# A change to a kernel

A Trainium2 kernel in raw Bass for eight cores. Each change is traced through the code before it is run; then its result is given, and at the end why.

## The inputs

From the reference program:

~~~python
kernel_name = 'mk_seq_preln_d1_jaxref_1024_c8040d'
def setup_inputs(seed: int = 0):
    np.random.seed(seed)
    _w = jnp.asarray
    def _L0_attn_setup():
        import jax, jax.numpy as jnp
        import numpy as np
        HEAD = 8
        BLOCK = 64
        D_MODEL = 1024
        key = jax.random.key(seed)
        ks = jax.random.split(key, 9)
        d = D_MODEL
        s = 0.02
        return {'src': jax.random.normal(ks[0], (4, 4096, d), dtype=jnp.float32), 'Wq': jax.random.normal(ks[1], (d, d), dtype=jnp.float32) * s, 'bq': jax.random.normal(ks[2], (d,), dtype=jnp.float32) * s, 'Wk': jax.random.normal(ks[3], (d, d), dtype=jnp.float32) * s, 'bk': jax.random.normal(ks[4], (d,), dtype=jnp.float32) * s, 'Wv': jax.random.normal(ks[5], (d, d), dtype=jnp.float32) * s, 'bv': jax.random.normal(ks[6], (d,), dtype=jnp.float32) * s, 'Wo': jax.random.normal(ks[7], (d, d), dtype=jnp.float32) * s, 'bo': jax.random.normal(ks[8], (d,), dtype=jnp.float32) * s}
    _L0_attn_in = _L0_attn_setup()
    def _L0_ffn_setup():
        import jax, jax.numpy as jnp
        import numpy as np
        import math
        BETA = 0.9
        THRESHOLD = 1.0
        NUM_STEPS = 5
        ALPHA = 2.0
        @jax.custom_vjp
        def spike_fn(u):
            return (u > 0).astype(u.dtype)
        def _spike_fwd(u):
            return (spike_fn(u), u)
        def _spike_bwd(u, g):
            s = jnp.pi / 2.0 * ALPHA * u
            return (g * (ALPHA / 2.0) / (1.0 + s * s),)
        spike_fn.defvjp(_spike_fwd, _spike_bwd)
        key = jax.random.key(seed)
        k1, k2, k3 = jax.random.split(key, 3)
        n_embd = 1024
        x = jax.random.normal(k1, (4, 2048, n_embd), dtype=jnp.float32)
        W_fc = jax.random.normal(k2, (4 * n_embd, n_embd), dtype=jnp.float32) / math.sqrt(n_embd)
        W_proj = jax.random.normal(k3, (n_embd, 4 * n_embd), dtype=jnp.float32) / math.sqrt(4 * n_embd)
        return {'x': x, 'W_fc': W_fc, 'W_proj': W_proj}
    _L0_ffn_in = _L0_ffn_setup()
    _d = {
        "L0_attn_src": _L0_attn_in["src"],
        "L0_attn_Wq": _L0_attn_in["Wq"],
        "L0_attn_bq": _L0_attn_in["bq"],
        "L0_attn_Wk": _L0_attn_in["Wk"],
        "L0_attn_bk": _L0_attn_in["bk"],
        "L0_attn_Wv": _L0_attn_in["Wv"],
        "L0_attn_bv": _L0_attn_in["bv"],
        "L0_attn_Wo": _L0_attn_in["Wo"],
        "L0_attn_bo": _L0_attn_in["bo"],
        "L0_ffn_W_fc": _L0_ffn_in["W_fc"],
        "L0_ffn_W_proj": _L0_ffn_in["W_proj"],
    }
    _x0 = _d["L0_attn_src"]
    _d["L0_attn_src"] = jax.random.normal(jax.random.fold_in(jax.random.key(seed), 1), (8, 2048, 1024), dtype=_x0.dtype)
    del _x0
    return _d
~~~

## The kernel

This version passes the check below.

~~~python
from contextlib import ExitStack
import numpy as np
import concourse.bass as bass
import concourse.mybir as mybir
from concourse.bass_utils import run_bass_kernel_spmd
F32 = mybir.dt.float32
BF16 = mybir.dt.bfloat16
ALU = mybir.AluOpType
AX = mybir.AxisListType
ACT = mybir.ActivationFunctionType
T = 2048
D = 1024
F = 4096
DKS = float(128 ** (-0.5))
EPS = 1e-5
BETA = 0.9
THRESHOLD = 1.0
NUM_STEPS = 5
def spikes(y):
    f = np.float32
    mem, total = f(0.0), 0
    for _ in range(NUM_STEPS):
        reset = f(THRESHOLD) if mem - f(THRESHOLD) > 0 else f(0.0)
        mem = f(f(f(BETA) * mem) + y) - reset
        total += bool(mem - f(THRESHOLD) > 0)
    return total
def spike_levels():
    levels = []
    for k in range(1, NUM_STEPS + 1):
        lo, hi = np.float32(0.0), np.float32(4.0)
        while np.nextafter(lo, hi) < hi:
            mid = np.float32((np.float64(lo) + np.float64(hi)) / 2)
            if spikes(mid) >= k:
                hi = mid
            else:
                lo = mid
        levels.append(float(lo))
    return levels
def qkv_keys(p):
    keys = []
    for h in range(8):
        keys += [("q", p, h), ("k", p, h)]
    return keys + [("v", p, tt, half) for half in range(2) for tt in range(4)]
EARLY_UP = 21
def block_keys(b):
    return qkv_keys(b + 1) if b < 3 else [("up", 0, fc) for fc in range(EARLY_UP)]
def main_order():
    keys = []
    for b in range(-1, 4):
        keys += block_keys(b)
        if b >= 0:
            keys += [("o", b, tt, half) for tt in range(4) for half in range(2)]
    keys += [("up", 0, fc) for fc in range(EARLY_UP, 32)]
    for t in range(1, 4):
        keys += [("up", t, fc) for fc in range(32)]
    return {k: n for n, k in enumerate(keys)}
def ln_unit(b, s, first):
    if b <= 2 and s >= first and (s - first) % 4 == 0 and (s - first) // 4 < 4:
        return 4 * (b + 2) + (s - first) // 4
    return None
LN_STATS, LN_RSTD, LN_SCALE, LN_TURN = 2, 3, 4, 6
def turn_order():
    keys = [("x", i) for i in range(4)]
    for b in range(-1, 4):
        for s in range(len(block_keys(b))):
            if (i := ln_unit(b, s, LN_TURN)) is not None:
                keys.append(("x", i))
            if b >= 0 and s % 2 == 1 and 3 <= s <= 17:
                keys.append(("pt", b, (s - 3) // 2))
    keys += [("x", i) for i in range(20, 32)]
    return {k: n for n, k in enumerate(keys)}
def build_nc():
    nc = bass.Bass("TRN2", target_bir_lowering=False)
    x_h = nc.dram_tensor("x", [T, D], F32, kind="ExternalInput").ap()
    wq_h = nc.dram_tensor("Wq", [8, 128, 1024], F32, kind="ExternalInput").ap()
    wk_h = nc.dram_tensor("Wk", [8, 128, 1024], F32, kind="ExternalInput").ap()
    wv_h = nc.dram_tensor("Wv", [2, 128, 4096], F32, kind="ExternalInput").ap()
    wo_h = nc.dram_tensor("Wo", [128, 8192], F32, kind="ExternalInput").ap()
    bias_h = nc.dram_tensor("bqkv", [128, 24], F32, kind="ExternalInput").ap()
    bo_h = nc.dram_tensor("bo", [D], F32, kind="ExternalInput").ap()
    w1_h = nc.dram_tensor("Wfc", [8, 128, 4096], F32, kind="ExternalInput").ap()
    w2_h = nc.dram_tensor("Wpr", [8, 128, 4096], F32, kind="ExternalInput").ap()
    out_h = nc.dram_tensor("out", [T, D], F32, kind="ExternalOutput").ap()
    x2_h = nc.dram_tensor("x2", [T, D], F32, kind="Internal").ap()
    ctx = ExitStack()
    e = ctx.enter_context
    base = (nc.sbuf_base + 63) // 64 * 64
    def at(name, offset, cols, dtype):
        return nc.alloc_sbuf_tensor_at(name, [128, cols], dtype, offset=base + offset)
    W1A, WQ, WK, WV, WO = 0, 49152, 65536, 81920, 98304
    WORK = 114688
    wq_sb = at("wq_sb", WQ, 8192, BF16)
    wk_sb = at("wk_sb", WK, 8192, BF16)
    wv_sb = at("wv_sb", WV, 8192, BF16)
    wo_sb = at("wo_sb", WO, 8192, BF16)
    xnt = [at(f"xnt_{i}", WORK + 8192 * i, 4096, BF16) for i in range(2)]
    q_sb = at("q_sb", WORK + 16384, 4096, BF16)
    k_sb = at("k_sb", WORK + 24576, 4096, BF16)
    V_AT, ATTN_AT = WORK + 32768, WORK + 40960
    v_sb = at("v_sb", V_AT, 4096, BF16)
    attn_sb = at("attn_sb", ATTN_AT, 4096, BF16)
    p_sb = [at(f"p_sb_{i}", WORK + 57344 + 512 * i, 256, BF16) for i in range(8)]
    bo_sb = at("bo_sb", WORK + 61440, 1024, F32)
    h_sb = [at(f"h_sb_{i}", WORK + 1024 * i, 512, BF16) for i in range(32)]
    xn2t = [at("xn2t_0", WORK + 49152, 4096, BF16), at("xn2t_1", WORK + 57344, 4096, BF16)]
    w1_at = [W1A + 8192 * i for i in range(6)] + [WQ, WQ + 8192]
    w2_at = [WK, WK + 8192, WV, WV + 8192, V_AT, ATTN_AT, WO, WO + 8192]
    w1_sb = [at(f"w1_sb_{i}", a, 4096, BF16) for i, a in enumerate(w1_at)]
    w2_sb = [at(f"w2_sb_{i}", a, 4096, BF16) for i, a in enumerate(w2_at)]
    xl = [at(f"xl_{i}", WORK + 65536 + 4096 * i, 1024, F32) for i in range(2)]
    xr = [at(f"xr_{i}", WORK + 73728 + 4096 * i, 1024, F32) for i in range(4)]
    xn = [at(f"xn_{i}", WORK + 90112 + 2048 * i, 1024, BF16) for i in range(2)]
    e_sb = [at(f"e_sb_{i}", WORK + 94208 + 1024 * i, 256, F32) for i in range(2)]
    pt_sb = [at(f"pt_sb_{i}", WORK + 96256 + 512 * i, 256, BF16) for i in range(2)]
    acc_sb = at("acc_sb", WORK + 94208, 1024, BF16)
    SMALL = WORK + 97280
    ident = at("ident", SMALL, 128, BF16)
    bias_sb = at("bias_sb", SMALL + 256, 24, F32)
    bqs_sb = at("bqs_sb", SMALL + 352, 8, F32)
    eps_sb = at("eps_sb", SMALL + 384, 1, F32)
    stat = [at(f"stat_{i}", SMALL + 416 + 64 * i, 12, F32) for i in range(2)]
    mv = [at(f"mv_{i}", SMALL + 544 + 32 * i, 2, F32) for i in range(2)]
    lnv = [at(f"lnv_{i}", SMALL + 608 + 32 * i, 1, F32) for i in range(2)]
    rstd = [at(f"rstd_{i}", SMALL + 672 + 32 * i, 1, F32) for i in range(2)]
    nmax = at("nmax", SMALL + 736, 4, F32)
    ssum = at("ssum", SMALL + 768, 4, F32)
    rsum = at("rsum", SMALL + 800, 4, F32)
    ps_m = [e(nc.psum_tensor(f"ps_m{i}", [128, 512], F32)) for i in range(3)]
    ps_t = e(nc.psum_tensor("ps_t", [128, 1024], BF16))
    ps_y = [e(nc.psum_tensor(f"ps_y{i}", [128, 1024], F32)) for i in range(2)]
    ps_s = [ps_y[0][:, 0:512], ps_y[0][:, 512:1024]]
    ps_v = ps_y[1]
    def sem(name):
        return e(nc.semaphore(name))
    ld_xr = [sem(f"ld_xr{i}") for i in range(4)]
    ld_xl = [sem(f"ld_xl{i}") for i in range(2)]
    ld_bias, ld_bo, ld_wo = sem("ld_bias"), sem("ld_bo"), sem("ld_wo")
    ld_wq = [sem(f"ld_wq{i}") for i in range(8)]
    ld_wk = [sem(f"ld_wk{i}") for i in range(8)]
    ld_wv = [sem(f"ld_wv{i}") for i in range(2)]
    ld_w1 = [sem(f"ld_w1{i}") for i in range(8)]
    ld_w2 = [sem(f"ld_w2{i}") for i in range(8)]
    st_x2 = [sem(f"st_x2{i}") for i in range(4)]
    st_out = [sem(f"st_out{i}") for i in range(4)]
    st_last = sem("st_last")
    full_m = [sem(f"full_m{i}") for i in range(3)]
    free_m = [sem(f"free_m{i}") for i in range(3)]
    full_t, free_t = sem("full_t"), sem("free_t")
    full_s, free_s = sem("full_s"), sem("free_s")
    full_v, free_v = sem("full_v"), sem("free_v")
    full_y, free_y = sem("full_y"), sem("free_y")
    ac_ln, ac_rstd, ac_exp = sem("ac_ln"), sem("ac_rstd"), sem("ac_exp")
    ve_var, ve_xn, ve_p, ve_sq = sem("ve_var"), sem("ve_xn"), sem("ve_p"), sem("ve_sq")
    ve_bqs, ve_eps, ve_out = sem("ve_bqs"), sem("ve_eps"), sem("ve_out")
    ve_c = sem("ve_c")
    gp_id = sem("gp_id")
    main_no = main_order()
    turn_no = turn_order()
    levels = spike_levels()
    def bank(key):
        return ps_m[main_no[key] % 3]
    def filled(key):
        return full_m[main_no[key] % 3], main_no[key] // 3 + 1
    def emptied(key):
        return free_m[main_no[key] % 3], main_no[key] // 3 + 1
    def ln_source(i):
        if i < 4:
            return xr[i], (ld_xr[i], 16)
        return xl[i % 2], (ld_xl[i % 2], 16 * ((i - 4) // 2 + 1))
    def ln_target(i):
        return xnt[i // 4 % 2] if i < 16 else xn2t[i // 4 % 2]
    def tensor_program(E):
        def turn_free(key):
            if turn_no[key] > 0:
                E.wait_ge(free_t, turn_no[key])
        def turn_x(i):
            E.wait_ge(ve_xn, i + 1)
            if i == 0:
                E.wait_ge(gp_id, 2)
            turn_free(("x", i))
            for c in range(8):
                m = E.transpose(ps_t[:, c * 128:(c + 1) * 128],
                                xn[i % 2][:, c * 128:(c + 1) * 128], ident[:])
            m.then_inc(full_t, 1)
        def main_free(key):
            if main_no[key] >= 3:
                E.wait_ge(free_m[main_no[key] % 3], main_no[key] // 3)
        def q_or_k(key):
            kind, p, h = key
            w_sb, loaded = (wq_sb, ld_wq) if kind == "q" else (wk_sb, ld_wk)
            if h == 0 and kind == "q":
                E.wait_ge(free_t, turn_no[("x", 4 * p + 3)] + 1)
            if p == 0:
                E.wait_ge(loaded[h], 16)
            main_free(key)
            for c in range(8):
                k0 = h * 1024 + c * 128
                m = E.matmul(bank(key)[:], w_sb[:, k0:k0 + 128],
                             xnt[p % 2][:, c * 512:(c + 1) * 512],
                             start=(c == 0), stop=(c == 7))
            m.then_inc(filled(key)[0], 1)
        def v_group(key):
            _, p, tt, half = key
            if p == 0:
                E.wait_ge(ld_wv[half], 16)
            main_free(key)
            for c in range(8):
                k0 = half * 4096 + c * 512
                m = E.matmul(bank(key)[:],
                             xnt[p % 2][:, c * 512 + tt * 128:c * 512 + (tt + 1) * 128],
                             wv_sb[:, k0:k0 + 512], start=(c == 0), stop=(c == 7))
            m.then_inc(filled(key)[0], 1)
        def o_group(key):
            _, p, tt, half = key
            if tt == 0 and half == 0:
                E.wait_ge(free_v, 8 * p + 8)
                if p == 0:
                    E.wait_ge(ld_wo, 16)
            main_free(key)
            for h in range(8):
                k0 = h * 1024 + half * 512
                m = E.matmul(bank(key)[:], attn_sb[:, h * 512 + tt * 128:h * 512 + (tt + 1) * 128],
                             wo_sb[:, k0:k0 + 512], start=(h == 0), stop=(h == 7))
            m.then_inc(filled(key)[0], 1)
        def up_group(key):
            _, t, fc = key
            if fc == 0:
                E.wait_ge(free_t, turn_no[("x", 16 + 4 * t + 3)] + 1)
            if t == 0 and fc % 4 == 0:
                E.wait_ge(ld_w1[fc // 4], 16)
            main_free(key)
            for c in range(8):
                k0 = (fc % 4) * 1024 + c * 128
                m = E.matmul(bank(key)[:], w1_sb[fc // 4][:, k0:k0 + 128],
                             xn2t[t % 2][:, c * 512:(c + 1) * 512],
                             start=(c == 0), stop=(c == 7))
            m.then_inc(filled(key)[0], 1)
        def main(key):
            if key[0] in "qk":
                q_or_k(key)
            elif key[0] == "v":
                v_group(key)
            elif key[0] == "o":
                o_group(key)
            else:
                up_group(key)
        def scores(p, h):
            n = 8 * p + h
            E.wait_ge(*emptied(("q", p, h)))
            E.wait_ge(*emptied(("k", p, h)))
            if n >= 2:
                E.wait_ge(free_s, n - 1)
            for bl in range(8):
                m = E.matmul(
                    ps_s[n % 2][(bl // 4) * 64:(bl // 4) * 64 + 64,
                                (bl % 4) * 64:(bl % 4) * 64 + 64],
                    q_sb[:, h * 512 + bl * 64:h * 512 + (bl + 1) * 64],
                    k_sb[:, h * 512 + bl * 64:h * 512 + (bl + 1) * 64],
                    start=True, stop=True)
            m.then_inc(full_s, 1)
        def turn_p(p, h):
            E.wait_ge(ve_p, 8 * p + h + 1)
            turn_free(("pt", p, h))
            for i in range(2):
                m = E.transpose(ps_t[:, i * 128:(i + 1) * 128],
                                p_sb[h][:, i * 128:(i + 1) * 128], ident[:])
            m.then_inc(full_t, 1)
        def values(p, h):
            n = 8 * p + h
            E.wait_ge(free_t, turn_no[("pt", p, h)] + 1)
            if h % 4 == 0:
                E.wait_ge(*emptied(("v", p, 3, h // 4)))
            if n > 0:
                E.wait_ge(free_v, n)
            for bl in range(8):
                kb = (bl % 2) * 64
                p0 = (bl % 4) // 2 * 128 + (bl // 4) * 64
                o0 = (bl % 2) * 512 + (bl // 2) * 64
                v0 = (bl // 2) * 1024 + h * 128
                m = E.matmul(ps_v[:, o0:o0 + 64], v_sb[kb:kb + 64, v0:v0 + 128],
                             pt_sb[h % 2][kb:kb + 64, p0:p0 + 64], start=True, stop=True)
            m.then_inc(full_v, 1)
        def y_free(t, tt):
            n = 4 * t + tt
            if n == 0:
                E.wait_ge(free_s, 32)
            elif n == 1:
                E.wait_ge(free_v, 32)
            else:
                E.wait_ge(free_y, n - 1)
        def down_step(t, tt, fc, half):
            if tt == 0 and half == 0:
                E.wait_ge(ve_sq, 32 * t + fc + 1)
                if t == 0 and fc % 4 == 0:
                    E.wait_ge(ld_w2[fc // 4], 16)
            k0 = (fc % 4) * 1024 + half * 512
            return E.matmul(ps_y[tt % 2][:, half * 512:(half + 1) * 512],
                            h_sb[fc][:, tt * 128:(tt + 1) * 128],
                            w2_sb[fc // 4][:, k0:k0 + 512], start=(fc == 0), stop=(fc == 31))
        for i in range(4):
            turn_x(i)
        for b in range(-1, 4):
            for s, key in enumerate(block_keys(b)):
                if (i := ln_unit(b, s, LN_TURN)) is not None:
                    turn_x(i)
                if b >= 0 and s % 2 == 0 and s < 16:
                    scores(b, s // 2)
                if b >= 0 and s % 2 == 1 and 3 <= s <= 17:
                    turn_p(b, (s - 3) // 2)
                if b >= 0 and s % 2 == 1 and 5 <= s <= 19:
                    values(b, (s - 5) // 2)
                main(key)
            if b >= 0:
                for tt in range(4):
                    for half in range(2):
                        main(("o", b, tt, half))
        for fc in range(EARLY_UP, 32):
            main(("up", 0, fc))
        for t in range(4):
            if t > 0:
                for fc in range(32):
                    main(("up", t, fc))
            for tt in range(4):
                y_free(t, tt)
                if t == 3 and tt == 3:
                    for half in range(2):
                        for fc in range(32):
                            m = down_step(t, tt, fc, half)
                        m.then_inc(full_y, 1)
                    continue
                for fc in range(32):
                    if t < 3 and tt in (1, 2) and fc % 16 == 0:
                        turn_x(16 + 4 * (t + 1) + 2 * (tt - 1) + fc // 16)
                    for half in range(2):
                        m = down_step(t, tt, fc, half)
                m.then_inc(full_y, 1)
    def scalar_program(E):
        def ln_rstd(i):
            E.wait_ge(ve_var, i + 1)
            if i == 0:
                E.wait_ge(ve_eps, 1)
            E.activation(lnv[i % 2][:], mv[i % 2][:, 1:2], ACT.Ln,
                         bias=eps_sb[:, 0:1]).then_inc(ac_ln, 1)
            E.wait_ge(ac_ln, i + 1)
            E.activation(rstd[i % 2][:], lnv[i % 2][:], ACT.Exp, scale=-0.5).then_inc(ac_rstd, 1)
        def turn_copy(i):
            E.wait_ge(full_t, turn_no[("x", i)] + 1)
            dst = ln_target(i)[:].rearrange("p (c t) -> p c t", c=8)
            E.copy(dst[:, :, (i % 4) * 128:(i % 4 + 1) * 128],
                   ps_t[:].rearrange("p (c t) -> p c t", c=8)).then_inc(free_t, 1)
        def main(key):
            E.wait_ge(*filled(key))
            if key[0] == "q":
                h = key[2]
                if key == ("q", 0, 0):
                    E.wait_ge(ve_bqs, 1)
                    E.wait_ge(ld_bias, 16)
                m = E.activation(q_sb[:, h * 512:(h + 1) * 512], bank(key)[:], ACT.Identity,
                                 bias=bqs_sb[:, h:h + 1], scale=DKS)
            elif key[0] == "k":
                h = key[2]
                m = E.activation(k_sb[:, h * 512:(h + 1) * 512], bank(key)[:], ACT.Identity,
                                 bias=bias_sb[:, 8 + h:9 + h])
            else:
                m = E.activation(h_sb[key[2]][:], bank(key)[:], ACT.Relu)
            m.then_inc(emptied(key)[0], 1)
        def exps(p, h):
            n = 8 * p + h
            E.wait_ge(free_s, n + 1)
            E.activation(e_sb[n % 2][:], e_sb[n % 2][:], ACT.Exp).then_inc(ac_exp, 1)
        def store_x2(p, tt):
            for half in range(2):
                E.wait_ge(*emptied(("o", p, tt, half)))
            j = 4 * p + tt
            E.dma_start(out=x2_h[j * 128:(j + 1) * 128, :], in_=xr[tt][:]).then_inc(st_x2[tt], 16)
        def value_copy(p, h):
            E.wait_ge(full_v, 8 * p + h + 1)
            src = bass.AP(ps_v[:].tensor, 0, [[1024, 128], [512, 2], [64, 4], [1, 64]])
            dst = bass.AP(attn_sb[:].tensor, h * 512, [[4096, 128], [64, 2], [128, 4], [1, 64]])
            E.activation(dst, src, ACT.Identity,
                         bias=bias_sb[:, 16 + h:17 + h]).then_inc(free_v, 1)
        E.dma_start(out=bias_sb[:], in_=bias_h).then_inc(ld_bias, 16)
        ln_rstd(0)
        ln_rstd(1)
        turn_copy(0)
        ln_rstd(2)
        turn_copy(1)
        ln_rstd(3)
        turn_copy(2)
        turn_copy(3)
        for b in range(-1, 4):
            for s, key in enumerate(block_keys(b)):
                if (i := ln_unit(b, s, LN_TURN)) is not None:
                    turn_copy(i)
                if b >= 0 and s % 2 == 1 and 5 <= s <= 19:
                    value_copy(b, (s - 5) // 2)
                if key[0] != "v":
                    main(key)
                if b >= 0 and s % 2 == 0 and s < 16:
                    exps(b, s // 2)
                if (i := ln_unit(b, s, LN_RSTD)) is not None:
                    ln_rstd(i)
            if b >= 0:
                for tt in range(4):
                    store_x2(b, tt)
        for fc in range(EARLY_UP, 32):
            main(("up", 0, fc))
        for t in range(4):
            if t > 0:
                for fc in range(32):
                    main(("up", t, fc))
            if t < 3:
                i = 20 + 4 * t
                ln_rstd(i)
                ln_rstd(i + 1)
                turn_copy(i)
                ln_rstd(i + 2)
                turn_copy(i + 1)
                ln_rstd(i + 3)
                turn_copy(i + 2)
                turn_copy(i + 3)
    def vector_program(E):
        steps = 0
        def chained(instruction):
            nonlocal steps
            steps += 1
            instruction.then_inc(ve_c, 1)
            return steps
        def ln_stats(i):
            src, loaded = ln_source(i)
            E.wait_ge(*loaded)
            chained(E.bn_stats(stat[i % 2][:, 0:6], src[:, 0:512]))
            n = chained(E.bn_stats(stat[i % 2][:, 6:12], src[:, 512:1024]))
            E.wait_ge(ve_c, n)
            E.bn_aggr(mv[i % 2][:], stat[i % 2][:]).then_inc(ve_var, 1)
        def ln_scale(i):
            src, _ = ln_source(i)
            E.wait_ge(ac_rstd, i + 1)
            if i >= 2:
                E.wait_ge(full_t, turn_no[("x", i - 2)] + 1)
            E.tensor_scalar(xn[i % 2][:], src[:], mv[i % 2][:, 0:1], rstd[i % 2][:, 0:1],
                            ALU.subtract, ALU.mult).then_inc(ve_xn, 1)
        def softmax_shift(p, h):
            n = 8 * p + h
            s4 = ps_s[n % 2][:, 0:256].rearrange("p (g k) -> p g k", g=4)
            E.wait_ge(full_s, n + 1)
            c = chained(E.tensor_reduce(nmax[:], s4, AX.X, ALU.max, negate=True))
            E.wait_ge(ve_c, c)
            E.tensor_tensor(e_sb[n % 2][:].rearrange("p (g k) -> p g k", g=4), s4,
                            nmax[:].unsqueeze(2).broadcast_to([128, 4, 64]),
                            ALU.add).then_inc(free_s, 1)
        def softmax_scale(p, h):
            n = 8 * p + h
            e4 = e_sb[n % 2][:].rearrange("p (g k) -> p g k", g=4)
            E.wait_ge(ac_exp, n + 1)
            c = chained(E.tensor_reduce(ssum[:], e4, AX.X, ALU.add))
            E.wait_ge(ve_c, c)
            c = chained(E.reciprocal(rsum[:], ssum[:]))
            E.wait_ge(ve_c, c)
            E.tensor_tensor(p_sb[h][:].rearrange("p (g k) -> p g k", g=4), e4,
                            rsum[:].unsqueeze(2).broadcast_to([128, 4, 64]),
                            ALU.mult).then_inc(ve_p, 1)
        def p_copy(p, h):
            E.wait_ge(full_t, turn_no[("pt", p, h)] + 1)
            E.tensor_copy(pt_sb[h % 2][:], ps_t[:, 0:256]).then_inc(free_t, 1)
        def v_copy(key):
            _, p, tt, half = key
            E.wait_ge(*filled(key))
            v0 = tt * 1024 + half * 512
            E.tensor_copy(v_sb[:, v0:v0 + 512], bank(key)[:]).then_inc(emptied(key)[0], 1)
        def add_bo(p, tt):
            E.wait_ge(ld_xr[tt], 16 * (p + 1))
            if p == 0 and tt == 0:
                E.wait_ge(ld_bo, 16)
            return chained(E.tensor_tensor(xr[tt][:], xr[tt][:], bo_sb[:], ALU.add))
        def o_add(p, tt, added):
            E.wait_ge(ve_c, added)
            for half in range(2):
                key = ("o", p, tt, half)
                hs = slice(half * 512, (half + 1) * 512)
                E.wait_ge(*filled(key))
                E.tensor_tensor(xr[tt][:, hs], bank(key)[:], xr[tt][:, hs],
                                ALU.add).then_inc(emptied(key)[0], 1)
        def square(t, fc):
            E.wait_ge(*emptied(("up", t, fc)))
            E.tensor_tensor(h_sb[fc][:], h_sb[fc][:], h_sb[fc][:], ALU.mult).then_inc(ve_sq, 1)
        def spike_count(y, acc, x, before, last):
            if before > 0:
                E.wait_ge(ve_out, before)
            c = chained(E.tensor_single_scalar(acc, y, levels[0], ALU.is_gt))
            for level in levels[1:]:
                E.wait_ge(ve_c, c)
                m = E.scalar_tensor_tensor(acc, y, level, acc, ALU.is_gt, ALU.add)
                if level != levels[-1]:
                    c = chained(m)
            m.then_inc(free_y, 1)
            E.wait_ge(free_y, last)
            E.scalar_tensor_tensor(x, acc, 1.0 / NUM_STEPS, x, ALU.mult,
                                   ALU.add).then_inc(ve_out, 1)
        def outputs(t, tt):
            n = 4 * t + tt
            E.wait_ge(full_y, n + 1)
            E.wait_ge(ld_xr[tt], 16 * (5 + t))
            spike_count(ps_y[tt % 2][:], acc_sb[:], xr[tt][:], n, n + 1)
        E.memset(eps_sb[:], EPS).then_inc(ve_eps, 1)
        ln_stats(0)
        ln_stats(1)
        ln_scale(0)
        ln_stats(2)
        ln_scale(1)
        ln_stats(3)
        ln_scale(2)
        E.wait_ge(ld_bias, 16)
        E.tensor_single_scalar(bqs_sb[:], bias_sb[:, 0:8], DKS, ALU.mult).then_inc(ve_bqs, 1)
        ln_scale(3)
        for b in range(-1, 4):
            keys = block_keys(b)
            added = {}
            for s, key in enumerate(keys):
                if b >= 0 and s % 2 == 0 and s < 16:
                    softmax_shift(b, s // 2)
                if b >= 0 and s % 2 == 1 and 3 <= s <= 17:
                    p_copy(b, (s - 3) // 2)
                if b >= 0 and s % 2 == 1 and s < 16:
                    softmax_scale(b, s // 2)
                if (i := ln_unit(b, s, LN_SCALE)) is not None:
                    ln_scale(i)
                if (i := ln_unit(b, s, LN_STATS)) is not None:
                    ln_stats(i)
                if key[0] == "v":
                    v_copy(key)
                if b == 3 and s > 0:
                    square(0, s - 1)
                if b >= 0 and s >= len(keys) - 4:
                    tt = s - (len(keys) - 4)
                    added[tt] = add_bo(b, tt)
            if b == 3:
                square(0, EARLY_UP - 1)
            if b >= 0:
                for tt in range(4):
                    o_add(b, tt, added[tt])
        for fc in range(EARLY_UP, 32):
            square(0, fc)
        for t in range(4):
            if t > 0:
                outputs(t - 1, 3)
                for fc in range(32):
                    square(t, fc)
            if t < 3:
                i = 20 + 4 * t
                ln_stats(i)
                ln_stats(i + 1)
                ln_scale(i)
                ln_scale(i + 1)
                ln_stats(i + 2)
                outputs(t, 0)
                ln_scale(i + 2)
                ln_stats(i + 3)
                ln_scale(i + 3)
            else:
                outputs(t, 0)
            outputs(t, 1)
            outputs(t, 2)
        E.wait_ge(ld_xr[3], 16 * 8)
        for half in range(2):
            hs = slice(half * 512, (half + 1) * 512)
            E.wait_ge(full_y, 16 + half)
            spike_count(ps_y[1][:, hs], acc_sb[:, hs], xr[3][:, hs], 15, 16 + half)
    def gpsimd_program(E):
        def w_load(dst, src, done):
            E.dma_start(out=dst, in_=src).then_inc(done, 16)
        def store_out(t, tt):
            j = 4 * t + tt
            E.wait_ge(ve_out, j + 1)
            E.dma_start(out=out_h[j * 128:(j + 1) * 128, :], in_=xr[tt][:]).then_inc(st_out[tt], 16)
        def w1_load(i):
            w_load(w1_sb[i][:], w1_h[i], ld_w1[i])
        def w2_load(i):
            w_load(w2_sb[i][:], w2_h[i], ld_w2[i])
        E.iota(ident[:], [[1, 128]], base=0, channel_multiplier=-1,
               allow_small_or_imprecise_dtypes=True).then_inc(gp_id, 1)
        E.wait_ge(gp_id, 1)
        E.tensor_single_scalar(ident[:], ident[:], 0.0, ALU.is_equal).then_inc(gp_id, 1)
        E.wait_ge(ld_xr[1], 16)
        for h in range(8):
            hs = slice(h * 1024, (h + 1) * 1024)
            w_load(wq_sb[:, hs], wq_h[h], ld_wq[h])
            w_load(wk_sb[:, hs], wk_h[h], ld_wk[h])
        for half in range(2):
            w_load(wv_sb[:, half * 4096:(half + 1) * 4096], wv_h[half], ld_wv[half])
        E.wait_ge(*filled(("v", 0, 0, 0)))
        w_load(wo_sb[:], wo_h, ld_wo)
        for i in range(6):
            E.wait_ge(*filled(("v", i // 2 + 1, 0, 0) if i % 2 else ("q", i // 2 + 1, 4)))
            w1_load(i)
        E.wait_ge(*filled(("q", 3, 7)))
        w1_load(6)
        w1_load(7)
        E.wait_ge(*filled(("k", 3, 7)))
        w2_load(0)
        w2_load(1)
        E.wait_ge(*filled(("v", 3, 3, 1)))
        w2_load(2)
        w2_load(3)
        E.wait_ge(full_v, 32)
        w2_load(4)
        E.wait_ge(*filled(("o", 3, 3, 1)))
        w2_load(5)
        w2_load(6)
        w2_load(7)
        for t in range(3):
            for tt in range(4):
                store_out(t, tt)
    def sync_program(E):
        def rows(src, j):
            return src[j * 128:(j + 1) * 128, :]
        def xl_load(i):
            src = rows(x_h, i) if i < 16 else rows(x2_h, i - 16)
            if i >= 6:
                E.wait_ge(ve_xn, i - 1)
            if i >= 16:
                E.wait_ge(st_x2[i % 4], 16 * ((i - 16) // 4 + 1))
            E.dma_start(out=xl[i % 2][:], in_=src).then_inc(ld_xl[i % 2], 16)
        def xr_load(k, tt):
            src = rows(x_h, 4 * k + tt) if k < 4 else rows(x2_h, 4 * (k - 4) + tt)
            if 0 < k < 5:
                E.wait_ge(st_x2[tt], 16 * k)
            elif k > 4:
                E.wait_ge(st_out[tt], 16 * (k - 4))
            E.dma_start(out=xr[tt][:], in_=src).then_inc(ld_xr[tt], 16)
        for tt in range(4):
            xr_load(0, tt)
        E.wait_ge(ld_wk[0], 16)
        for i in range(4, 8):
            xl_load(i)
        E.dma_start(out=bo_sb[:], in_=bass.AP(bo_h.tensor, 0, [[0, 128], [1, 1024]])).then_inc(ld_bo, 16)
        xl_load(8)
        xl_load(9)
        for b in range(3):
            for i in (4 * b + 10, 4 * b + 11):
                xl_load(i)
            if b > 0:
                for tt in range(4):
                    xr_load(b, tt)
            for i in (4 * b + 12, 4 * b + 13):
                xl_load(i)
        for tt in range(4):
            xr_load(3, tt)
        for t in range(4):
            if 0 < t < 3:
                for i in (4 * t + 20, 4 * t + 21):
                    xl_load(i)
            for tt in range(4):
                xr_load(4 + t, tt)
            if t < 3:
                for i in (4 * t + 22, 4 * t + 23):
                    xl_load(i)
        for tt in range(3):
            E.wait_ge(ve_out, 13 + tt)
            E.dma_start(out=rows(out_h, 12 + tt), in_=xr[tt][:]).then_inc(st_last, 16)
        for half in range(2):
            hs = slice(half * 512, (half + 1) * 512)
            E.wait_ge(ve_out, 16 + half)
            E.dma_start(out=rows(out_h, 15)[:, hs], in_=xr[3][:, hs]).then_inc(st_last, 16)
        for tt in range(4):
            E.wait_ge(st_out[tt], 16 * 3)
        E.wait_ge(st_last, 16 * 5)
    with nc.Block() as block:
        @block.tensor
        def _(E):
            tensor_program(E)
        @block.vector
        def _(E):
            vector_program(E)
        @block.scalar
        def _(E):
            scalar_program(E)
        @block.gpsimd
        def _(E):
            gpsimd_program(E)
        @block.sync
        def _(E):
            sync_program(E)
    ctx.close()
    return nc
_NC_CACHE = None
def get_nc():
    global _NC_CACHE
    if _NC_CACHE is None:
        _NC_CACHE = build_nc()
    return _NC_CACHE
def kernel(L0_attn_src, L0_attn_Wq, L0_attn_bq, L0_attn_Wk, L0_attn_bk,
           L0_attn_Wv, L0_attn_bv, L0_attn_Wo, L0_attn_bo,
           L0_ffn_W_fc, L0_ffn_W_proj):
    nc = get_nc()
    def f32(a):
        return np.asarray(a, dtype=np.float32)
    def whole(a):
        return np.ascontiguousarray(a)
    x = f32(L0_attn_src)
    def by_head(w):
        return whole(f32(w).reshape(8, 128, 8, 128).transpose(2, 1, 0, 3).reshape(8, 128, 1024))
    wv = f32(L0_attn_Wv).reshape(8, 128, 2, 512).transpose(2, 1, 0, 3).reshape(2, 128, 4096)
    wo = f32(L0_attn_Wo).reshape(8, 128, 1024).transpose(1, 0, 2).reshape(128, 8192)
    bias = np.stack([f32(b).reshape(8, 128) for b in (L0_attn_bq, L0_attn_bk, L0_attn_bv)])
    w1 = f32(L0_ffn_W_fc).reshape(8, 4, 128, 8, 128).transpose(0, 4, 1, 3, 2).reshape(8, 128, 4096)
    w2 = f32(L0_ffn_W_proj).reshape(1024, 8, 4, 128).transpose(1, 3, 2, 0).reshape(8, 128, 4096)
    common = {
        "Wq": by_head(L0_attn_Wq),
        "Wk": by_head(L0_attn_Wk),
        "Wv": whole(wv),
        "Wo": whole(wo),
        "bqkv": whole(bias.transpose(2, 0, 1).reshape(128, 24)),
        "bo": whole(f32(L0_attn_bo)),
        "Wfc": whole(w1),
        "Wpr": whole(w2),
    }
    in_maps = [dict(common, x=whole(x[c])) for c in range(8)]
    res = run_bass_kernel_spmd(nc, in_maps, core_ids=list(range(8)))
    return np.stack([res.results[c]["out"] for c in range(8)], axis=0)
~~~

## The check

Each version is built for the chip and then run in the instruction-level simulator with its race detector on. The run must end, and the outputs must be finite and agree with the reference within bounds. A version can fail by a data race, a semaphore race, a deadlock, NaN or inf, wrong values, a read of memory that it has not written, or a refusal by the build. The simulator fills memory that was never written with NaN and refuses most reads of bytes that still belong to an earlier tile.

## Change 1, to the kernel above

~~~diff
--- before.py
+++ after.py
@@ -58,6 +58,7 @@
     if b <= 2 and s >= first and (s - first) % 4 == 0 and (s - first) // 4 < 4:
         return 4 * (b + 2) + (s - first) // 4
     return None
+LAST = [(2, 0, 512), (2, 512, 512), (3, 0, 512), (3, 512, 256), (3, 768, 256)]
 LN_STATS, LN_RSTD, LN_SCALE, LN_TURN = 2, 3, 4, 6
 def turn_order():
     keys = [("x", i) for i in range(4)]
@@ -288,15 +289,15 @@
                 E.wait_ge(free_v, 32)
             else:
                 E.wait_ge(free_y, n - 1)
-        def down_step(t, tt, fc, half):
-            if tt == 0 and half == 0:
+        def down_step(t, tt, fc, first, n):
+            if tt == 0 and first == 0:
                 E.wait_ge(ve_sq, 32 * t + fc + 1)
                 if t == 0 and fc % 4 == 0:
                     E.wait_ge(ld_w2[fc // 4], 16)
-            k0 = (fc % 4) * 1024 + half * 512
-            return E.matmul(ps_y[tt % 2][:, half * 512:(half + 1) * 512],
+            k0 = (fc % 4) * 1024 + first
+            return E.matmul(ps_y[tt % 2][:, first:first + n],
                             h_sb[fc][:, tt * 128:(tt + 1) * 128],
-                            w2_sb[fc // 4][:, k0:k0 + 512], start=(fc == 0), stop=(fc == 31))
+                            w2_sb[fc // 4][:, k0:k0 + n], start=(fc == 0), stop=(fc == 31))
         for i in range(4):
             turn_x(i)
         for b in range(-1, 4):
@@ -322,17 +323,17 @@
                     main(("up", t, fc))
             for tt in range(4):
                 y_free(t, tt)
-                if t == 3 and tt == 3:
-                    for half in range(2):
+                if t == 3 and tt >= 2:
+                    for _, first, n in (piece for piece in LAST if piece[0] == tt):
                         for fc in range(32):
-                            m = down_step(t, tt, fc, half)
+                            m = down_step(t, tt, fc, first, n)
                         m.then_inc(full_y, 1)
                     continue
                 for fc in range(32):
                     if t < 3 and tt in (1, 2) and fc % 16 == 0:
                         turn_x(16 + 4 * (t + 1) + 2 * (tt - 1) + fc // 16)
                     for half in range(2):
-                        m = down_step(t, tt, fc, half)
+                        m = down_step(t, tt, fc, half * 512, 512)
                 m.then_inc(full_y, 1)
     def scalar_program(E):
         def ln_rstd(i):
@@ -560,12 +561,14 @@
             else:
                 outputs(t, 0)
             outputs(t, 1)
-            outputs(t, 2)
-        E.wait_ge(ld_xr[3], 16 * 8)
-        for half in range(2):
-            hs = slice(half * 512, (half + 1) * 512)
-            E.wait_ge(full_y, 16 + half)
-            spike_count(ps_y[1][:, hs], acc_sb[:, hs], xr[3][:, hs], 15, 16 + half)
+            if t < 3:
+                outputs(t, 2)
+        for n, (tt, first, cols) in enumerate(LAST):
+            cs = slice(first, first + cols)
+            E.wait_ge(full_y, 15 + n)
+            E.wait_ge(ld_xr[tt], 16 * 8)
+            spike_count(ps_y[tt % 2][:, cs], acc_sb[:, cs], xr[tt][:, cs],
+                        max(14, 13 + n if n < 4 else 16), 15 + n)
     def gpsimd_program(E):
         def w_load(dst, src, done):
             E.dma_start(out=dst, in_=src).then_inc(done, 16)
@@ -655,16 +658,16 @@
             if t < 3:
                 for i in (4 * t + 22, 4 * t + 23):
                     xl_load(i)
-        for tt in range(3):
+        for tt in range(2):
             E.wait_ge(ve_out, 13 + tt)
             E.dma_start(out=rows(out_h, 12 + tt), in_=xr[tt][:]).then_inc(st_last, 16)
-        for half in range(2):
-            hs = slice(half * 512, (half + 1) * 512)
-            E.wait_ge(ve_out, 16 + half)
-            E.dma_start(out=rows(out_h, 15)[:, hs], in_=xr[3][:, hs]).then_inc(st_last, 16)
+        for n, (tt, first, cols) in enumerate(LAST):
+            cs = slice(first, first + cols)
+            E.wait_ge(ve_out, 15 + n)
+            E.dma_start(out=rows(out_h, 12 + tt)[:, cs], in_=xr[tt][:, cs]).then_inc(st_last, 16)
         for tt in range(4):
             E.wait_ge(st_out[tt], 16 * 3)
-        E.wait_ge(st_last, 16 * 5)
+        E.wait_ge(st_last, 16 * 7)
     with nc.Block() as block:
         @block.tensor
         def _(E):
~~~

### Trace

1. The diff, hunk by hunk.
- `LAST` is new: pieces 0..4 = (2,0,512), (2,512,512), (3,0,512), (3,512,256), (3,768,256).
- `down_step` takes `first, n` and slices `ps_y[tt % 2]` and `w2_sb` with them.
- Tensor: at t=3, tt 2 and 3 run piece by piece, one `full_y` increment per piece. The ordinary call passes `half * 512, 512`.
- Vector: `outputs(3, 2)` is dropped, and a loop over `LAST` calls `spike_count` on column slices of `ps_y`, `acc_sb` and `xr`, with new `before` and `last` values.
- Sync: whole-row stores for tt 0 and 1, five sliced stores, and a final `st_last` wait of 16 * 7.

2. Does the ordinary `down_step` still address the same bytes? With half=1, first=512, so k0 = (fc % 4) * 1024 + 512 and the output is columns 512:1024, as before. The guard `tt == 0 and first == 0` equals the old half==0 guard. For piece 4, k0 = (fc % 4)*1024 + 768 and the slice ends at (fc % 4)*1024 + 1024, inside the 4096 columns. At fc=31 that is 3840:4096. The moving operand is 256 wide and the output stays within one bank. Addresses hold.

3. `full_y` counts. Groups 0..13 (t=0..2 gives 12, then tt 0 and 1 of t=3) give 14. Piece n brings it to 15+n: 15, 16, 17, 18, 19. Vector waits `E.wait_ge(full_y, 15 + n)`. Each wait names the last matmul of its own piece, and the Trainium skill's TensorE page states that MATMULs start and complete in program order. The counts match.

4. `free_y` counts. Each `outputs` adds one, so 14 after group 13. In `spike_count` the last comparison increments it, and the next line waits `last` = 15+n, which equals the new count. `y_free(3,2)` has n=14 and waits 13: group 12, the previous user of `ps_y[0]`, has been read. `y_free(3,3)` has n=15 and waits 14: group 13, the previous user of `ps_y[1]`, has been read. Both reuses of a pair of banks are covered at entry.

5. Is `acc_sb` rewritten while an earlier instruction still reads it? The expression gives `before` = 14, 14, 15, 16, 16. `ve_out` is 14 after group 13, then 15..19 after the pieces.
- Pieces 0 and 1 overwrite halves last read by group 13: 14 suffices.
- Piece 2 overwrites 0:512, last read by piece 0: 15.
- Piece 3 overwrites 512:768 and piece 4 overwrites 768:1024, both last read by piece 1: 16.
Within a piece, `ve_c` waits separate the chained comparisons. Ordered by these values.

6. Is `xr` loaded before the pieces use it? Sync loads k=0..7 per tt, so 8 loads and 128 = `16 * 8`. The new loop waits that for tt=2 as well as tt=3, replacing the wait inside the dropped `outputs(3, 2)`. Pieces touch disjoint columns, so each `xr` column receives one spike update. That closes the removed wait.

7. The stores. tt 0 and 1 wait `ve_out` 13 and 14. Piece n waits 15+n, its own increment, and writes rows of 12+tt in its own columns: 0:512, 512:1024 for row block 14, and 0:512, 512:768, 768:1024 for block 15. Every output column is covered once. There are 2+5 = 7 stores, so `st_last` 112 is the full sum. GpSimd stores only t<3, with waits up to 12. The counting is complete.

8. PSUM layout. `ps_m` takes three banks, `ps_t` (1024 bf16 = 2 KiB) one, and each `ps_y` 1024 fp32 = 4 KiB = two. `ps_y[1]` therefore holds columns 0:512 in one bank and 512:1024 in the next. Where do piece boundaries fall? Pieces 0, 1 and 2 each own a whole bank. Pieces 3 and 4 have columns 512:768 and 768:1024, both in the second bank of `ps_y[1]`.

9. Can TensorE write piece 4 while VectorE reads piece 3? The tensor lines are `for fc in range(32): m = down_step(t, tt, fc, first, n)` then `m.then_inc(full_y, 1)`, and the next piece starts. `y_free` is called once per tt, ahead of all pieces. `down_step` waits only when tt == 0. So after raising `full_y` to 18, TensorE issues 32 matmuls into 768:1024 with no wait on `free_y`. Vector, released by `full_y` ≥ 18, reads `ps_y[1][:, 512:768]` five times. Vector's wait on `ve_out` 16 concerns its own earlier work, and nothing makes it wait for 19.

10. Do disjoint columns save this? The Trainium skill's PSUM page says no: a TensorE write and a VectorE read on one bank and quadrant at the same time raise a collision, disjoint columns included, and colliding reads mostly return wrong data. All four quadrants are in use by both. The `start` flag of piece 4 clears only status bits and leaves piece 3's finished data, so that flag is harmless; the simultaneous access is what remains.

11. Is overlap realistic? Piece 4 takes about 32 × 109 ns ≈ 3.5 µs warm. Piece 2's five PSUM reads by vector at 512 columns take about 5 × 0.66 ≈ 3.3 µs plus the final SBUF update, near piece 3's 3.5 µs on TensorE. Vector thus turns to piece 3 near the time TensorE starts piece 4, and reads for some 2 µs inside its 3.5 µs. Even with other timing, no semaphore orders the two.

12. Do the other new splits share the fault? While vector reads piece 0, TensorE writes piece 1 in the other bank of `ps_y[0]`. Reading piece 1 overlaps piece 2 in `ps_y[1]`. Reading piece 2 overlaps piece 3 in the second bank of `ps_y[1]`. Those are different banks throughout. Only the 3/4 pair collides.

13. Weighing: counts, addresses, accumulator reuse and stores are consistent, so a hang, a semaphore race or an unwritten read is unlikely. The forecast is a PSUM bank conflict between TensorE's piece 4 and VectorE's read of piece 3, reported as a race ahead of any value comparison.

Verdict before the run: it fails with a data race (chance of passing: 6 in 100).

### Result

The version failed with a data race.

~~~text
PsumBankConflict: PSUM bank conflict (core 0): DVE READ(ps_y1) and the earlier PE WRITE(ps_y1) both use PSUM bank 7, partitions 0-31, and nothing orders them: the earlier instruction is PE instruction #3933 and engine DVE is only synchronized with PE instructions through #3904.
Prior Instruction I-4818 :  PE Matmult out=[dt.float32@ps_y1_set+768:[[1024, 128], [1, 256]]] in=[dt.bfloat16@w2_sb_7_111_set+768:[[4096, 128], [1, 256]], dt.bfloat16@h_sb_28_90_set+384:[[512, 128], [1, 128]]] start_tensor_calc=False stop_tensor_calc=False tile_size=(128, 128) tile_position=(0, 0) 
Current Instruction I-6138 : DVE TensorScalarPtr out=[dt.bfloat16@acc_sb_124_set+512:[[1024, 128], [1, 256]]] in=[dt.float32@ps_y1_set+512:[[1024, 128], [1, 256]], 0.24419429898262024] op0=AluOpType.is_gt reverse0=False op1=AluOpType.bypass reverse1=False apply_transpose=False is_tensor_scalar_addr=False is_scalar_tensor_tensor=False is_tensor_tensor_scan=False negate_second_output=False  update:S[ve_c]++1
~~~

## Trying a fix

Step 9 found it: #3904 ends piece 3, #3933 is piece 4's `h_sb_28` matmul, and VectorE's first comparison reads `ps_y1` columns 512:768 in bank 7. Piece 4 needs another bank: columns 0:256 of `ps_y[0]`, free once piece 0's comparisons raise `free_y` to 15.

~~~diff
--- before.py
+++ after.py
@@ -171,4 +171,8 @@
     def ln_target(i):
         return xnt[i // 4 % 2] if i < 16 else xn2t[i // 4 % 2]
+    def y_part(tt, first, cols):
+        if first == 768:
+            return ps_y[0][:, 0:cols]
+        return ps_y[tt % 2][:, first:first + cols]
     def tensor_program(E):
         def turn_free(key):
@@ -296,5 +300,5 @@
                     E.wait_ge(ld_w2[fc // 4], 16)
             k0 = (fc % 4) * 1024 + first
-            return E.matmul(ps_y[tt % 2][:, first:first + n],
+            return E.matmul(y_part(tt, first, n),
                             h_sb[fc][:, tt * 128:(tt + 1) * 128],
                             w2_sb[fc // 4][:, k0:k0 + n], start=(fc == 0), stop=(fc == 31))
@@ -326,4 +330,6 @@
                 if t == 3 and tt >= 2:
                     for _, first, n in (piece for piece in LAST if piece[0] == tt):
+                        if first == 768:
+                            E.wait_ge(free_y, 15)
                         for fc in range(32):
                             m = down_step(t, tt, fc, first, n)
@@ -568,5 +574,5 @@
             E.wait_ge(full_y, 15 + n)
             E.wait_ge(ld_xr[tt], 16 * 8)
-            spike_count(ps_y[tt % 2][:, cs], acc_sb[:, cs], xr[tt][:, cs],
+            spike_count(y_part(tt, first, cols), acc_sb[:, cs], xr[tt][:, cs],
                         max(14, 13 + n if n < 4 else 16), 15 + n)
     def gpsimd_program(E):
~~~

Piece 4 now has a bank that no unfinished VectorE read uses: pieces 1, 2 and 3 lie in banks 5, 6 and 7, and `free_y` 15 covers piece 0's reads of bank 4. That count needs only `full_y` 15 and earlier work, so no cycle arises. Both engines take the address from one helper, and weights, `acc_sb` and `xr` keep their columns. The remaining risk is a hidden fault in the sliced stores or accumulator reuse, whose counts recount correctly. Chance of passing: 93 in 100.

The patched version passed the check.

The run confirms that piece 4 no longer conflicts with VectorE's read of piece 3 and that the outputs agree; the patched version was not run on a chip. The patch cures the fault. All five pieces of `LAST` stay, and VectorE's reads of pieces 1 to 3 may still overlap piece 4's matmuls. It gives up only a start of piece 4 before piece 0's comparisons end.

## Why change 1 failed

The rule comes from the Trainium skill's PSUM page: a TensorE write and a VectorE read must not meet in one bank and quadrant, whatever the columns. When they coincide it reports a collision error and mostly wrong reads, so a run on the chip could end with that error and wrong values. Before the change each half filled a whole bank, so reading one half and writing the other used different banks.

The trace in hindsight. The forecast was right, and by the true cause. Steps 8 and 9 together decide it, step 10 applies the per-bank rule, and step 12 rightly clears the other neighbouring pieces. The counts hold on recount: `full_y` 15 to 19, `before` 14, 14, 15, 16, 16, and seven stores giving 112. Step 11's timing of the overlap is an estimate that was not run; the checker needed only the missing order. The patched version keeps the semaphore increments, the accumulator reuse and the sliced stores, adds one wait on `free_y`, and passes, which supports steps 3, 5, 6 and 7 and the counts of step 4 in the simulator.

To carry over. When a matmul output is cut into smaller pieces so that evacuation can start sooner, compute each piece's PSUM bank; two pieces in one bank and quadrant need a semaphore order between the first piece's reads and the second piece's matmuls, even with disjoint columns. Otherwise the second piece needs a different bank or quadrant, with its matmuls ordered after the last reader of that bank and quadrant.
